# A change to a kernel

A Trainium2 kernel in Tile for eight cores. Each change is traced through the code before it is run; then its result is given, and at the end why.

## The inputs

From the reference program:

~~~python
kernel_name = 'mk_seq_preln_d1_jaxref_r4_da95c1'
_drawn_inputs = setup_float32
def setup_float32(seed: int=0):
    np.random.seed(seed)
    _w = jnp.asarray
    def _L0_attn_setup():
        import jax, jax.numpy as jnp
        import numpy as np
        B, S, D = (4, 512, 256)
        key = jax.random.key(0)
        k1, k2, k3, k4 = jax.random.split(key, 4)
        x = jax.random.normal(k1, (B, S, D), dtype=jnp.float32)
        Qw = jax.random.normal(k2, (D, D), dtype=jnp.float32) / 40
        Kw = jax.random.normal(k3, (D, D), dtype=jnp.float32) / 40
        Vw = jax.random.normal(k4, (D, D), dtype=jnp.float32) / 40
        return {'x': x, 'Qw': Qw, 'Kw': Kw, 'Vw': Vw}
    _L0_attn_in = _L0_attn_setup()
    def _L0_ffn_setup():
        import jax, jax.numpy as jnp
        import numpy as np
        D_IN, D_H, D_OUT = (256, 256, 256)
        D_MOE = 1024
        N_EXPERTS = 8
        TOP_K = 2
        key = jax.random.key(0)
        ks = jax.random.split(key, 10)
        s = lambda d: 1.0 / np.sqrt(d)
        x = jax.random.normal(ks[0], (2, 512, D_IN), dtype=jnp.float32)
        W_in = jax.random.normal(ks[1], (D_IN, D_H), dtype=jnp.float32) * s(D_IN)
        b_in = jnp.zeros((D_H,), jnp.float32)
        W_gate = jax.random.normal(ks[2], (D_H, N_EXPERTS), dtype=jnp.float32) * s(D_H)
        b_gate = jnp.zeros((N_EXPERTS,), jnp.float32)
        W1 = jax.random.normal(ks[3], (N_EXPERTS, D_H, D_MOE), dtype=jnp.float32) * s(D_H)
        b1 = jnp.zeros((N_EXPERTS, D_MOE), jnp.float32)
        W2 = jax.random.normal(ks[4], (N_EXPERTS, D_MOE, D_H), dtype=jnp.float32) * s(D_MOE)
        b2 = jnp.zeros((N_EXPERTS, D_H), jnp.float32)
        W_out = jax.random.normal(ks[5], (D_H, D_OUT), dtype=jnp.float32) * s(D_H)
        b_out = jnp.zeros((D_OUT,), jnp.float32)
        return {'x': x, 'W_in': W_in, 'b_in': b_in, 'W_gate': W_gate, 'b_gate': b_gate, 'W1': W1, 'b1': b1, 'W2': W2, 'b2': b2, 'W_out': W_out, 'b_out': b_out}
    _L0_ffn_in = _L0_ffn_setup()
    _d = {'L0_attn_x': _L0_attn_in['x'], 'L0_attn_Qw': _L0_attn_in['Qw'], 'L0_attn_Kw': _L0_attn_in['Kw'], 'L0_attn_Vw': _L0_attn_in['Vw'], 'L0_ffn_W_in': _L0_ffn_in['W_in'], 'L0_ffn_b_in': _L0_ffn_in['b_in'], 'L0_ffn_W_gate': _L0_ffn_in['W_gate'], 'L0_ffn_b_gate': _L0_ffn_in['b_gate'], 'L0_ffn_W1': _L0_ffn_in['W1'], 'L0_ffn_b1': _L0_ffn_in['b1'], 'L0_ffn_W2': _L0_ffn_in['W2'], 'L0_ffn_b2': _L0_ffn_in['b2'], 'L0_ffn_W_out': _L0_ffn_in['W_out'], 'L0_ffn_b_out': _L0_ffn_in['b_out']}
    _x0 = _d['L0_attn_x']
    _d['L0_attn_x'] = jax.random.normal(jax.random.fold_in(jax.random.key(0), 1), (1, 4096, 256), dtype=_x0.dtype)
    del _x0
    return _d
def setup_float32(seed=0):
    import zlib
    import numpy as np
    out = dict(_drawn_inputs(seed))
    spreads = {'L0_ffn_b_in': (0.0, 0.1),
     'L0_ffn_b_gate': (0.0, 0.1),
     'L0_ffn_b1': (0.0, 0.1),
     'L0_ffn_b2': (0.0, 0.1),
     'L0_ffn_b_out': (0.0, 0.1)}
    factors = {}
    for name, (base, spread) in spreads.items():
        noise = np.random.default_rng([zlib.crc32(name.encode()), seed]).standard_normal(out[name].shape)
        drawn = base * np.exp(spread * noise) if base else spread * noise
        out[name] = jnp.asarray(drawn.astype(out[name].dtype))
    for name, factor in factors.items():
        out[name] = (out[name] * factor).astype(out[name].dtype)
    return out
def setup_inputs():
    return {k: jnp.asarray(v).astype(jnp.bfloat16) for k, v in setup_float32(0).items()}
~~~

## The kernel

This version passes the check below. Parts that the changes do not touch are left out, as marked.

~~~python
import itertools
import ml_dtypes
import numpy as np
from concourse import bass, mybir
BF = mybir.dt.bfloat16
F32 = mybir.dt.float32
ACT = mybir.ActivationFunctionType
ALU = mybir.AluOpType
AX = mybir.AxisListType
ENG = mybir.EngineType
D = 256
NE = 8
CAP = 96
EPS = 1e-5
LIMIT = 95
SAFE = 60.0
def input_shard_spec():
    return {}
def run(*gens):
    for g in gens:
        for _ in g:
            pass
def weave(main, side, ratio, lead=0.0):
    credit = -lead * ratio
    for _ in main:
        credit += ratio
        while credit >= 1:
            credit -= 1
            next(side, None)
    for _ in side:
        pass
def chained(*gs):
    for g in gs:
        yield from g
def alternate(a, b):
    live = [a, b]
    while live:
        for g in list(live):
            if next(g, "end") == "end":
                live.remove(g)
            else:
                yield
def kernel(tc, ins, outs):
# ... lines 44 to 54 left out
    with (
        tc.tile_pool(name="const", bufs=1) as cpool,
        tc.tile_pool(name="big", bufs=1) as big,
        tc.tile_pool(name="work", bufs=2) as work,
        tc.tile_pool(name="work4", bufs=4) as work4,
        tc.tile_pool(name="slowp", bufs=1) as slowp,
        tc.tile_pool(name="ps", bufs=8, space=bass.MemoryType.PSUM) as psp,
        tc.manual_schedule(engines={ENG.PE, ENG.Activation, ENG.DVE, ENG.Pool, ENG.SP}),
    ):
        def bank(dt=F32):
            n = 512 if dt == F32 else 1024
            return psp.tile([128, n], dt, tag="bank", name="bank")
        mask = cpool.tile([128, 16], BF, name="mask")
        xo = cpool.tile([128, 4, D], BF, name="xo")
        wq = cpool.tile([128, 2, D], BF, name="wq")
        wk = cpool.tile([128, 2, D], BF, name="wk")
        winT = cpool.tile([128, 2, D], BF, name="winT")
        wv = cpool.tile([128, 2, D], BF, name="wv")
        win = cpool.tile([128, 2, D], BF, name="win")
        wout = cpool.tile([128, 2, D], BF, name="wout")
        wg = cpool.tile([128, 2, NE], BF, name="wg")
        b1r = cpool.tile([64, 128], BF, name="b1r")
        b2 = cpool.tile([NE, D], BF, name="b2")
        bin_c = cpool.tile([128, 2], BF, name="bin_c")
        bin_b = cpool.tile([128, D], BF, name="bin_b")
        bout_b = cpool.tile([128, D], BF, name="bout_b")
        bg_b = cpool.tile([128, NE], BF, name="bg_b")
        xa = [big.tile([128, 4, D + 8], BF, name=f"xa{g}") for g in range(8)]
        xT = [big.tile([128, 2, 512], BF, name=f"xT{g}") for g in range(8)]
        w1 = [big.tile([128, 2, 1024], BF, name=f"w1_{e}") for e in range(NE)]
        w2 = [big.tile([128, 8, D], BF, name=f"w2_{e}") for e in range(NE)]
        def two(ap):
            return ap.rearrange("(c p) n -> p c n", p=128)
        def load_xa(eng, g):
            eng.dma_start(out=xa[g][:, :, 0:D], in_=x2d[512 * g : 512 * (g + 1), :].rearrange("(j p) d -> p j d", p=128))
        def load_xT(g):
            nc.sync.dma_start_transpose(out=xT[g][:], in_=x2d[512 * g : 512 * (g + 1), :])
# ... lines 92 to 103 left out
        ident = cpool.tile([128, 128], BF, name="ident")
        identf = cpool.tile([128, 128], F32, name="identf")
        upp = cpool.tile([128, 128], BF, name="upp")
        onesb = cpool.tile([128, 128], BF, name="onesb")
        cen = cpool.tile([128, 2, D], BF, name="cen")
        meanf = cpool.tile([128, 128], F32, name="meanf")
        iot = cpool.tile([128, CAP], BF, name="iot")
        epsc = cpool.tile([128, 1], F32, name="epsc")
        nc.vector.memset(epsc[:], EPS)
        nc.vector.memset(onesb[:], 1.0)
        nc.vector.memset(cen[:], -1.0 / D)
        nc.vector.memset(meanf[:], 1.0 / D)
        nc.gpsimd.affine_select(out=ident[:], in_=onesb[:], pattern=[[-1, 128]], compare_op=ALU.is_equal, fill=0.0, base=0, channel_multiplier=1)
        for c in range(2):
            nc.vector.tensor_scalar(out=cen[:, c, c * 128 : (c + 1) * 128], in0=ident[:], scalar1=-1.0 / D, scalar2=None, op0=ALU.add)
        gpid = nc.gpsimd.partition_id()
        pbuf = []
        for i in range(8):
            t = big.tile([128, 256], BF, name=f"pb{i}")
            if i:
                nc.gpsimd.memset(t[:, 0 : 16 * i], 0.0)
            pbuf.append(t)
        load_xa(nc.gpsimd, 2)
        nc.gpsimd.dma_start(out=mask[:], in_=mk_d[bass.ds(gpid, 1), :, :].rearrange("r k q -> (r k) q"))
        for g in range(3, 8):
            load_xa(nc.gpsimd, g)
        qidx = cpool.tile([128, 4], F32, name="qidx")
        nc.gpsimd.affine_select(out=upp[:], in_=onesb[:], pattern=[[1, 128]], compare_op=ALU.is_gt, fill=0.0, base=0, channel_multiplier=-1)
        nc.gpsimd.iota(iot[:], pattern=[[1, CAP]], base=1, channel_multiplier=0, allow_small_or_imprecise_dtypes=True)
        if LIMIT < CAP:
            nc.gpsimd.memset(iot[:, LIMIT:], 999.0)
        nc.gpsimd.tensor_copy(out=identf[:], in_=ident[:])
        iow = cpool.tile([128, 32], F32, name="iow")
        nc.gpsimd.iota(iow[:], pattern=[[1, 32]], base=1, channel_multiplier=0, allow_small_or_imprecise_dtypes=True)
        thr = cpool.tile([128, 6], F32, name="thr")
        nc.gpsimd.iota(thr[:], pattern=[[32, 6]], base=LIMIT, channel_multiplier=0, allow_small_or_imprecise_dtypes=True)
        nc.sync.dma_start(out=wv[:], in_=two(ins["L0_attn_Vw"][:, :]))
        nc.sync.dma_start_transpose(out=winT[:], in_=ins["L0_ffn_W_in"][:, :])
# ... lines 142 to 157 left out
        def var256(st, n, pool, tagp, eng=nc.vector):
            dd = pool.tile([128, n], F32, name=tagp + "dd")
            vv = pool.tile([128, n], F32, name=tagp + "vv")
            eng.tensor_tensor(out=dd[:], in0=st[:, :, 1], in1=st[:, :, 4], op=ALU.subtract)
            eng.tensor_tensor(out=vv[:], in0=st[:, :, 2], in1=st[:, :, 5], op=ALU.add)
            eng.tensor_tensor(out=dd[:], in0=dd[:], in1=dd[:], op=ALU.mult)
            if eng is nc.vector:
                eng.scalar_tensor_tensor(out=vv[:], in0=dd[:], scalar=64.0, in1=vv[:], op0=ALU.mult, op1=ALU.add)
            else:
                eng.tensor_scalar(out=dd[:], in0=dd[:], scalar1=64.0, scalar2=None, op0=ALU.mult)
                eng.tensor_tensor(out=vv[:], in0=dd[:], in1=vv[:], op=ALU.add)
            return vv
        A = cpool.tile([128, 2, D], BF, name="A")
        qT = cpool.tile([128, 2, 512], BF, name="qT")
        qmax = cpool.tile([128, 1], F32, name="qmax")
        bad = cpool.tile([128, 1], mybir.dt.int32, name="bad")
        oslow = cpool.tile([128, 4, D + 1], F32, name="oslow")
        def bound():
            sq = cpool.tile([128, 2, 512], BF, name="sq")
            nc.gpsimd.tensor_tensor(out=sq[:, :, 0:256], in0=qT[:, :, 0:256], in1=qT[:, :, 0:256], op=ALU.mult)
            yield
            nc.gpsimd.tensor_tensor(out=sq[:, 0, 256:512], in0=qT[:, 0, 256:512], in1=qT[:, 0, 256:512], op=ALU.mult)
            nc.vector.tensor_tensor(out=sq[:, 1, 256:512], in0=qT[:, 1, 256:512], in1=qT[:, 1, 256:512], op=ALU.mult)
            yield
            ps = bank()
            for c in range(2):
                nc.tensor.matmul(ps[:], lhsT=onesb[:], rhs=sq[:, c, :], start=(c == 0), stop=(c == 1))
            nc.vector.tensor_reduce(out=qmax[:], in_=ps[:], axis=AX.X, op=ALU.max)
            nc.vector.tensor_scalar(out=bad[:], in0=qmax[:], scalar1=(SAFE / 16.0) ** 2, scalar2=0.0, op0=ALU.is_le, op1=ALU.is_equal)
            yield
        def slow_attention():
            sa = slowp.tile([128, 2048], F32, tag="sa", name="sa")
            sb = slowp.tile([128, 4096], BF, tag="sb", name="sb")
            kio = sa[:, 0:512]
            s = sa[:, 512:1024]
            xk = sb[:, 0:1024].rearrange("p (j d) -> p j d", j=4)
            xn = sb[:, 1024:2052].rearrange("p (j d) -> p j d", j=4)
            xnT = sb[:, 2064:3088].rearrange("p (c n) -> p c n", c=2)
            pe = sb[:, 0:512]
            tp = bank(BF)
            sp = bank()
            op = bank()
            pT = sb[:, 512:1024]
            qg = slowp.tile([128, 4], F32, name="qg")
            mrun = slowp.tile([128, 4], F32, name="mrun")
            nc.gpsimd.iota(kio, pattern=[[1, 512]], base=0, channel_multiplier=0, allow_small_or_imprecise_dtypes=True)
            nc.vector.tensor_copy(out=qg[:], in_=qidx[:])
            nc.vector.memset(mrun[:], -1e30)
            nc.vector.memset(oslow[:], 0.0)
            with tc.For_i(0, 4096, 512) as k0:
                nc.sync.dma_start(out=xk, in_=x2d[bass.ds(k0, 512), :].rearrange("(j p) d -> p j d", p=128))
                st = slowp.tile([128, 4, 6], F32, name="sts")
                for j in range(4):
                    nc.vector.bn_stats(out=st[:, j, :], in_=xk[:, j, :])
                vv = var256(st, 4, slowp, "sl")
                rs = slowp.tile([128, 4], F32, name="rss")
                me = slowp.tile([128, 4], F32, name="mes")
                nc.scalar.activation(out=rs[:], in_=vv[:], func=ACT.Ln, bias=epsc[:], scale=1.0 / D)
                nc.scalar.activation(out=rs[:], in_=rs[:], func=ACT.Exp, scale=-0.5)
                nc.vector.tensor_tensor(out=me[:], in0=st[:, :, 1], in1=st[:, :, 4], op=ALU.add)
                nc.vector.tensor_scalar(out=me[:], in0=me[:], scalar1=0.5, scalar2=None, op0=ALU.mult)
                nc.vector.memset(xn[:, :, D : D + 1], 1.0)
                for j in range(4):
                    nc.vector.tensor_scalar(out=xn[:, j, 0:D], in0=xk[:, j, :], scalar1=me[:, j : j + 1], scalar2=rs[:, j : j + 1], op0=ALU.subtract, op1=ALU.mult)
                for c in range(2):
                    for j in range(4):
                        nc.tensor.transpose(tp[:, c * 512 + j * 128 : c * 512 + (j + 1) * 128], xn[:, j, c * 128 : (c + 1) * 128], ident[:])
                nc.vector.tensor_copy(out=sb[:, 2064:3088], in_=tp[:])
                for t in range(4):
                    for c in range(2):
                        nc.tensor.matmul(sp[:], lhsT=qT[:, c, t * 128 : (t + 1) * 128], rhs=xnT[:, c, :], start=(c == 0), stop=(c == 1))
                    nc.vector.tensor_scalar(out=s, in0=kio, scalar1=qg[:, t : t + 1], scalar2=-1e30, op0=ALU.is_gt, op1=ALU.mult)
                    nc.vector.tensor_tensor(out=s, in0=s, in1=sp[:], op=ALU.add)
                    mn = slowp.tile([128, 1], F32, name="mn")
                    cr = slowp.tile([128, 1], F32, name="cr")
                    nc.vector.tensor_reduce(out=mn[:], in_=s, axis=AX.X, op=ALU.max)
                    nc.vector.tensor_tensor(out=mn[:], in0=mn[:], in1=mrun[:, t : t + 1], op=ALU.max)
                    nc.vector.tensor_tensor(out=cr[:], in0=mrun[:, t : t + 1], in1=mn[:], op=ALU.subtract)
                    nc.vector.tensor_copy(out=mrun[:, t : t + 1], in_=mn[:])
                    nc.scalar.activation(out=cr[:], in_=cr[:], func=ACT.Exp)
                    nc.vector.tensor_scalar(out=s, in0=s, scalar1=mn[:], scalar2=None, op0=ALU.subtract)
                    nc.scalar.activation(out=pe, in_=s, func=ACT.Exp)
                    for j in range(4):
                        nc.tensor.transpose(tp[:, j * 128 : (j + 1) * 128], pe[:, j * 128 : (j + 1) * 128], ident[:])
                    nc.vector.tensor_copy(out=pT, in_=tp[:, 0:512])
                    for j in range(4):
                        nc.tensor.matmul(op[:, 0 : D + 1], lhsT=pT[:, j * 128 : (j + 1) * 128], rhs=xn[:, j, :], start=(j == 0), stop=(j == 3))
                    nc.vector.scalar_tensor_tensor(out=oslow[:, t, :], in0=oslow[:, t, :], scalar=cr[:], in1=op[:, 0 : D + 1], op0=ALU.mult, op1=ALU.add)
                nc.vector.tensor_scalar(out=qg[:], in0=qg[:], scalar1=-512.0, scalar2=None, op0=ALU.add)
        ALLE = (ENG.PE, ENG.Activation, ENG.DVE, ENG.Pool, ENG.SP)
        def guard_softmax():
            r = nc.values_load(bad[0:1, 0:1], engines=ALLE, min_val=0, max_val=1)
            with tc.If(r != 0):
                slow_attention()
                for t in range(2):
                    nc.vector.tensor_copy(out=opsum[t][:, 0 : D + 1], in_=oslow[:, t, :])
        def guard_merge(h):
            r = nc.vector.value_load(bad[0:1, 0:1], min_val=0, max_val=1)
            with tc.If(r != 0):
                for i in range(2):
                    nc.vector.tensor_copy(out=opsum[2 * h + i][:, 0 : D + 1], in_=oslow[:, 2 * h + i, :])
        def make_A():
            wqT = cpool.tile([128, 2, D], BF, name="wqT")
            wkTc = cpool.tile([128, 2, D], BF, name="wkTc")
            kp = bank()
            qp = bank(BF)
            for m in range(2):
                for c in range(2):
                    nc.tensor.matmul(kp[:, m * D : (m + 1) * D], lhsT=wk[:, c, m * 128 : (m + 1) * 128], rhs=cen[:, c, :], start=(c == 0), stop=(c == 1))
            for c in range(2):
                for m in range(2):
                    nc.tensor.transpose(qp[:, m * D + c * 128 : m * D + (c + 1) * 128], wq[:, c, m * 128 : (m + 1) * 128], ident[:])
            nc.scalar.mul(out=wkTc[:].rearrange("p c n -> p (c n)"), in_=kp[:], mul=1.0 / 16.0)
            nc.vector.tensor_copy(out=wqT[:].rearrange("p c n -> p (c n)"), in_=qp[:, 0:512])
            yield
            aps = bank()
            for m in range(2):
                for c in range(2):
                    nc.tensor.matmul(aps[:, m * D : (m + 1) * D], lhsT=wqT[:, c, m * 128 : (m + 1) * 128], rhs=wkTc[:, c, :], start=(c == 0), stop=(c == 1))
            nc.scalar.copy(out=A[:].rearrange("p c n -> p (c n)"), in_=aps[:])
            yield
        xn = cpool.tile([128, 4, D], BF, name="xno")
        xnT = cpool.tile([128, 2, 512], BF, name="xnoT")
        def own(h):
            st = work.tile([128, 2, 6], F32, name="sto")
            for i in range(2):
                nc.vector.bn_stats(out=st[:, i, :], in_=xo[:, 2 * h + i, :])
            yield
            eng = nc.vector
            vv = var256(st, 2, work, "o")
            me = work.tile([128, 2], F32, name="meo")
            rs = work.tile([128, 2], F32, name="rso")
            nmr = work.tile([128, 2], F32, name="nmr")
            nc.scalar.activation(out=rs[:], in_=vv[:], func=ACT.Ln, bias=epsc[:], scale=1.0 / D)
            eng.tensor_tensor(out=me[:], in0=st[:, :, 1], in1=st[:, :, 4], op=ALU.add)
            nc.scalar.activation(out=rs[:], in_=rs[:], func=ACT.Exp, scale=-0.5)
            eng.tensor_scalar(out=me[:], in0=me[:], scalar1=0.5, scalar2=None, op0=ALU.mult)
            if h == 0:
                nc.vector.scalar_tensor_tensor(out=nmr[:], in0=me[:], scalar=-1.0, in1=rs[:], op0=ALU.mult, op1=ALU.mult)
            yield
            if h:
                yield
            i = 2 * h
            eng.tensor_scalar(out=xn[:, i, :], in0=xo[:, i, :], scalar1=me[:, 0:1], scalar2=rs[:, 0:1], op0=ALU.subtract, op1=ALU.mult)
            if h:
                eng.tensor_scalar(out=xn[:, i + 1, :], in0=xo[:, i + 1, :], scalar1=me[:, 1:2], scalar2=rs[:, 1:2], op0=ALU.subtract, op1=ALU.mult)
            else:
                nc.scalar.activation(out=xn[:, i + 1, :], in_=xo[:, i + 1, :], func=ACT.Identity, scale=rs[:, 1:2], bias=nmr[:, 1:2])
            yield
            if h:
                yield
            tps = bank(BF)
            for i in range(2):
                for c in range(2):
                    nc.tensor.transpose(tps[:, c * 256 + i * 128 : c * 256 + (i + 1) * 128], xn[:, 2 * h + i, c * 128 : (c + 1) * 128], ident[:])
            lo, hi = 256 * h, 256 * h + 256
            nc.vector.tensor_copy(out=xnT[:, 0, lo:hi], in_=tps[:, 0:256])
            nc.scalar.copy(out=xnT[:, 1, lo:hi], in_=tps[:, 256:512])
            yield
            if h:
                yield
            qps = bank()
            for m in range(2):
                for c in range(2):
                    nc.tensor.matmul(qps[:, m * 256 : (m + 1) * 256], lhsT=A[:, c, m * 128 : (m + 1) * 128], rhs=xnT[:, c, lo:hi], start=(c == 0), stop=(c == 1))
            nc.vector.tensor_copy(out=qT[:, 0, lo:hi], in_=qps[:, 0:256])
            nc.scalar.copy(out=qT[:, 1, lo:hi], in_=qps[:, 256:512])
            yield
        opsum = {}
        rs_g = [None] * 8
        lr_g = [None] * 8
        var_g = [None] * 8
        def stats(g):
            st = work.tile([128, 4, 6], F32, name="st")
            for j in range(4):
                nc.vector.bn_stats(out=st[:, j, :], in_=xa[g][:, j, 0:D])
                if j == 1:
                    yield
            yield
            var_g[g] = var256(st, 4, cpool, f"s{g}", nc.gpsimd if g in (2, 3) else nc.vector)
            yield
        def scales(g):
            ln = work.tile([128, 4], F32, name="ln")
            rs = cpool.tile([128, 4], F32, name=f"rs{g}")
            lr = cpool.tile([128, 4], F32, name=f"lr{g}")
            rs_g[g] = rs
            lr_g[g] = lr
            nc.scalar.activation(out=ln[:], in_=var_g[g][:], func=ACT.Ln, bias=epsc[:], scale=1.0 / D)
            nc.scalar.activation(out=rs[:], in_=ln[:], func=ACT.Exp, scale=-0.5)
            nc.scalar.mul(out=lr[:], in_=ln[:], mul=-0.5)
            nc.scalar.activation(out=xa[g][:, :, D : D + 1], in_=ln[:].unsqueeze(2), func=ACT.Exp, scale=0.5)
        def attention(h, lag=3):
            nkb = 16 * (h + 1)
            q = []
            def pv(kb, p, off0):
                g, j = divmod(kb, 4)
                for i in range(2):
                    t = 2 * h + i
                    if kb >= 8 * (t + 1):
                        continue
                    if kb == 0:
                        opsum[t] = bank()
                    off = off0[i]
                    nc.tensor.matmul(
                        opsum[t][:, 0 : D + 1],
                        lhsT=p[:, off : off + 128],
                        rhs=xa[g][:, j, 0 : D + 1],
                        start=(kb == 0),
                        stop=(kb == 8 * t + 7),
                    )
            for kb in range(nkb):
                g, j = divmod(kb, 4)
                rk = kb - 16 * h
                sp = bank()
                if rk < 0:
                    lo, n = 0, 256
                    p = work4.tile([128, 256], BF, name="pfull", bufs=5)
                    rel = 0
                    off0 = (0, 128)
                else:
                    lo, n = 16 * rk, 256 - 16 * rk
                    p = pbuf[rk % 8]
                    base = 128 * (rk // 8)
                    rel = lo - base
                    off0 = (0 - base, 128 - base)
                for c in range(2):
                    nc.tensor.matmul(
                        sp[:, 0:n],
                        lhsT=xT[g][:, c, j * 128 : (j + 1) * 128],
                        rhs=qT[:, c, 256 * h + lo : 256 * h + 256],
                        start=(c == 0),
                        stop=(c == 1),
                        skip_group_check=True,
                    )
                    if c == 0 and rk >= 0:
                        nc.tensor.matmul(sp[:, 0:16], lhsT=ident[:], rhs=mask[:], start=False, stop=False, skip_group_check=True)
                if rs_g[g] is None:
                    scales(g)
                nc.scalar.activation(out=p[:, rel : rel + n], in_=sp[:, 0:n], func=ACT.Exp, scale=rs_g[g][:, j : j + 1], bias=lr_g[g][:, j : j + 1])
                q.append((kb, p, off0))
                if len(q) > lag:
                    pv(*q.pop(0))
                yield
            while q:
                pv(*q.pop(0))
                yield
        wvc = cpool.tile([128, 2, D], BF, name="wvc")
        winc = cpool.tile([128, 2, D], BF, name="winc")
        wgc = cpool.tile([128, 2, NE], F32, name="wgc")
        gb = cpool.tile([128, NE], F32, name="gb")
        b1T = cpool.tile([128, 64], F32, name="b1T")
        def prep_weights():
            for src, dst in ((wv, wvc), (win, winc)):
                ps = bank()
                for m in range(2):
                    for c in range(2):
                        nc.tensor.matmul(ps[:, m * D : (m + 1) * D], lhsT=cen[:, c, m * 128 : (m + 1) * 128], rhs=src[:, c, :], start=(c == 0), stop=(c == 1))
                nc.vector.tensor_copy(out=dst[:, 0, :], in_=ps[:, 0:D])
                nc.scalar.copy(out=dst[:, 1, :], in_=ps[:, D : 2 * D])
                yield
            wgf = cpool.tile([128, 2, NE], F32, name="wgf")
            ps = bank()
            for m in range(2):
                for c in range(2):
                    nc.tensor.matmul(ps[:, m * NE : (m + 1) * NE], lhsT=winT[:, c, m * 128 : (m + 1) * 128], rhs=wg[:, c, :], start=(c == 0), stop=(c == 1))
            nc.scalar.copy(out=wgf[:].rearrange("p c n -> p (c n)"), in_=ps[:, 0 : 2 * NE])
            yield
            yield
            ps = bank()
            for c in range(2):
                nc.tensor.matmul(ps[:, 0:NE], lhsT=meanf[:], rhs=wgf[:, c, :], start=(c == 0), stop=(c == 1))
            for c in range(2):
                nc.vector.tensor_tensor(out=wgc[:, c, :], in0=wgf[:, c, :], in1=ps[:, 0:NE], op=ALU.subtract)
            yield
            binr = cpool.tile([128, 2, 128], BF, name="binr")
            for c in range(2):
                nc.gpsimd.tensor_copy(out=binr[:, c, :], in_=bin_c[:, c : c + 1].broadcast_to([128, 128]))
            ps = bank()
            for c in range(2):
                nc.tensor.matmul(ps[:, 0:NE], lhsT=binr[:, c, :], rhs=wg[:, c, :], start=(c == 0), stop=(c == 1))
            nc.vector.tensor_tensor(out=gb[:], in0=ps[:, 0:NE], in1=bg_b[:], op=ALU.add)
            yield
            ps = bank(BF)
            nc.tensor.transpose(ps[:, 0:64], b1r[:], ident[0:64, 0:64])
            nc.vector.tensor_copy(out=b1T[:], in_=ps[:, 0:64])
            yield
        x2 = cpool.tile([128, 4, D], F32, name="x2")
        tt = cpool.tile([128, 4, D], BF, name="tt")
        routed = {}
        posk = cpool.tile([128, 4, NE], F32, name="posk")
        gatek = cpool.tile([128, 4, NE], BF, name="gatek")
        nmax = cpool.tile([128, 2, 2], F32, name="nmax")
        nwin = cpool.tile([128, 2], mybir.dt.int32, name="nwin")
        def chain(h):
            x2Tf = work.tile([128, 2, 2, 128], F32, name="x2Tf")
            x2Tb = work.tile([128, 2, 2, 128], BF, name="x2Tb")
            st = work.tile([128, 2, 6], F32, name="st2")
            lg = work.tile([128, 2, NE], F32, name="lg")
            rden = work.tile([128, 2], F32, name="rden")
# ... lines 457 to 459 left out
            for i in range(2):
                t = 2 * h + i
                ob = work4.tile([128, D], BF, name="ob")
                if i == 0:
                    nc.scalar.copy(out=ob[:], in_=opsum[t][:, 0:D])
                else:
                    nc.vector.tensor_copy(out=ob[:], in_=opsum[t][:, 0:D])
# ... lines 467 to 470 left out
            for i in range(2):
# ... lines 472 to 474 left out
                oT = work4.tile([128, 2, 128], BF, name="oT")
                if i == 0:
                    nc.vector.tensor_copy(out=oT[:].rearrange("p c n -> p (c n)"), in_=tp[:, 0:256])
                else:
                    nc.scalar.copy(out=oT[:].rearrange("p c n -> p (c n)"), in_=tp[:, 0:256])
                oTs.append(oT)
            yield
            for i in range(2):
                t = 2 * h + i
                yp = bank()
                for c in range(2):
                    nc.tensor.matmul(yp[:, 0:D], lhsT=oTs[i][:, c, :], rhs=wvc[:, c, :], start=(c == 0), stop=(c == 1))
                nc.vector.scalar_tensor_tensor(out=x2[:, t, :], in0=yp[:, 0:D], scalar=rden[:, i : i + 1], in1=xo[:, t, :], op0=ALU.mult, op1=ALU.add)
            yield
            for i in range(2):
                t = 2 * h + i
                xp = bank()
                for c in range(2):
                    nc.tensor.transpose(xp[:, c * 128 : (c + 1) * 128], x2[:, t, c * 128 : (c + 1) * 128], identf[:])
                nc.vector.bn_stats(out=st[:, i, :], in_=x2[:, t, :])
                nc.scalar.copy(out=x2Tf[:, i].rearrange("p c n -> p (c n)"), in_=xp[:, 0:256])
            vv = var256(st, 2, work, "p")
            rs = work.tile([128, 2], F32, name="rs2")
            nc.scalar.activation(out=rs[:], in_=vv[:], func=ACT.Ln, bias=epsc[:], scale=1.0 / D)
            nc.scalar.activation(out=rs[:], in_=rs[:], func=ACT.Exp, scale=-0.5)
            nc.gpsimd.tensor_copy(out=x2Tb[:], in_=x2Tf[:])
            for i in range(2):
                t = 2 * h + i
                nc.gpsimd.tensor_tensor(out=x2[:, t, :], in0=x2[:, t, :], in1=bout_b[:], op=ALU.add)
            yield
            lp = bank()
# ... lines 506 to 508 left out
            for i in range(2):
                nc.vector.scalar_tensor_tensor(out=lg[:, i, :], in0=lp[:, i * NE : (i + 1) * NE], scalar=rs[:, i : i + 1], in1=gb[:], op0=ALU.mult, op1=ALU.add)
            m8 = work.tile([128, 2, NE], F32, name="m8")
            ex = work.tile([128, 2, NE], F32, name="ex")
            sel = work.tile([128, 2, NE], BF, name="sel")
            for i in range(2):
                nc.vector.max(out=m8[:, i, :], in_=lg[:, i, :])
            for i in range(2):
                nc.vector.tensor_scalar(out=sel[:, i, :], in0=lg[:, i, :], scalar1=m8[:, i, 1:2], scalar2=None, op0=ALU.is_ge)
            for i in range(2):
                nc.vector.tensor_scalar(out=ex[:, i, :], in0=lg[:, i, :], scalar1=m8[:, i, 0:1], scalar2=None, op0=ALU.subtract)
            nc.scalar.activation(out=ex[:], in_=ex[:], func=ACT.Exp)
            yield
            pp = bank()
# ... lines 523 to 533 left out
            pos = posk[:, 2 * h : 2 * h + 2, :]
            nc.vector.scalar_tensor_tensor(out=pos, in0=pp[:, 0 : 2 * NE].rearrange("p (i e) -> p i e", i=2), scalar=1.0, in1=sel[:], op0=ALU.add, op1=ALU.mult)
            nc.vector.tensor_reduce(out=nmax[:, h, :], in_=pp[:, 2 * NE : 3 * NE].rearrange("p (g e) -> p g e", g=2), axis=AX.X, op=ALU.max)
            if h == 1:
                count_windows()
            P = slowp.tile([128, 2, NE, CAP], BF, name="P")
            PK = slowp.tile([128, 2, NE * CAP], BF, name="PK")
            gate = gatek[:, 2 * h : 2 * h + 2, :]
            kept = work.tile([128, 2, NE], BF, name="kept")
            den = work.tile([128, 2], F32, name="den")
            for i in range(2):
# ... lines 545 to 549 left out
                )
                nc.vector.scalar_tensor_tensor(out=tt[:, 2 * h + i, :], in0=tps[i][:, 0:D], scalar=rs[:, i : i + 1], in1=bin_b[:], op0=ALU.mult, op1=ALU.add)
                yield
            nc.vector.tensor_tensor(out=ex[:], in0=ex[:], in1=sel[:], op=ALU.mult)
            nc.vector.tensor_reduce(out=den[:], in_=ex[:], axis=AX.X, op=ALU.add)
            nc.vector.reciprocal(out=den[:], in_=den[:])
            for k in range(2):
                nc.vector.tensor_scalar(out=gate[:, k, :], in0=ex[:, k, :], scalar1=den[:, k : k + 1], scalar2=None, op0=ALU.mult)
            for i in range(2):
                nc.vector.scalar_tensor_tensor(out=kept[:, i, :], in0=pos[:, i, :], scalar=float(LIMIT), in1=gate[:, i, :], op0=ALU.is_le, op1=ALU.mult)
            for i in range(2):
                for lo, hi, at in ((0, 64, 0), (64, 96, 512)):
                    w = hi - lo
                    nc.gpsimd.tensor_tensor(
                        out=PK[:, i, at : at + NE * w].rearrange("p (e s) -> p e s", e=NE),
                        in0=P[:, i, :, lo:hi],
                        in1=gate[:, i, :].unsqueeze(2).broadcast_to([128, NE, w]),
                        op=ALU.mult,
                    )
                nc.gpsimd.tensor_copy(out=PK[:, i, 512:768].rearrange("p (e s) -> p e s", e=NE)[:, :, 31:32], in_=kept[:, i, :].unsqueeze(2))
            yield
            tg = work.tile([128, 2, NE * CAP], BF, name="tg")
            nn = 4 * CAP
            for g in range(2):
                for c in range(2):
# ... lines 575 to 585 left out
                    else:
                        nc.scalar.copy(out=tg[:, c, g * nn : (g + 1) * nn], in_=ps[:, 0:nn])
                yield
            routed[h] = [tg]
            G = work.tile([128, 6, 2, 128], BF, name="G")
# ... lines 591 to 593 left out
            gT = work.tile([NE, 256], BF, name="gT")
# ... lines 595 to 605 left out
        def overflow(g):
            r = nc.values_load(nwin[0:1, g : g + 1], engines=ALLE, min_val=0, max_val=6)
            with tc.If(r != 0):
                posw = slowp.tile([128, 4, 4], F32, name="posw")
# ... lines 610 to 613 left out
                eb = slowp.tile([128, D], BF, name="ebw")
                sa = slowp.tile([128, 4096], BF, tag="sa", name="sa")
                sb = slowp.tile([128, 4096], BF, tag="sb", name="sb")
# ... lines 617 to 690 left out
        def count_windows():
            cw = work.tile([128, 4, 6], F32, name="cw")
            cs = work.tile([128, 2, 2], F32, name="cs")
            nc.vector.tensor_tensor(
                out=cw[:],
                in0=thr[:].unsqueeze(1).broadcast_to([128, 4, 6]),
                in1=nmax[:].rearrange("p h g -> p (h g)").unsqueeze(2).broadcast_to([128, 4, 6]),
                op=ALU.is_lt,
            )
            nc.vector.tensor_reduce(out=cs[:].rearrange("p h g -> p (h g)"), in_=cw[:], axis=AX.X, op=ALU.add)
            nc.vector.tensor_tensor(out=nwin[:], in0=cs[:, 0, :], in1=cs[:, 1, :], op=ALU.max)
        mine = [big.tile([128, 2, D], BF, name=f"mine{h}") for h in range(2)]
        hid = [big.tile([128, 8, CAP], BF, name=f"hid{e}") for e in range(NE)]
        nb1T = cpool.tile([128, 64], F32, name="nb1T")
        nact = [4 if e in (5, 6) else 3 for e in range(NE)]
        def prep_hidden():
            nc.gpsimd.tensor_scalar(out=nb1T[:], in0=b1T[:], scalar1=-1.0, scalar2=None, op0=ALU.mult)
            for e in range(NE):
                nc.gpsimd.memset(hid[e][:, 0 : nact[e], LIMIT:CAP], 0.0)
                nc.gpsimd.memset(hid[e][:, nact[e] :, LIMIT:CAP], 0.0)
                nc.gpsimd.tensor_copy(out=hid[e][:, nact[e] :, CAP - 1 : CAP], in_=b1T[:, 8 * e + nact[e] : 8 * e + 8].unsqueeze(2))
        def experts(h):
            tg = routed[h][0]
            mo = []
            hts = {}
            def s1(e):
                hT = hid[e]
                hts[e] = hT
                for half in range(2):
# ... lines 720 to 731 left out
                    for mm in range(min(na, 4)):
                        m = half * 4 + mm
                        nc.scalar.activation(out=hT[:, m, 0:LIMIT], in_=hp[:, mm * CAP : mm * CAP + LIMIT], func=ACT.Relu, bias=b1T[:, e * 8 + m : e * 8 + m + 1])
                    m0 = max(na, 0)
                    if m0 < 4:
# ... lines 737 to 743 left out
            def start_mo():
                gT = routed[h][1]
                mo.append(bank())
                for c in range(2):
                    nc.tensor.matmul(mo[0][:, c * 256 : (c + 1) * 256], lhsT=b2[:, c * 128 : (c + 1) * 128], rhs=gT[:], start=(c == 0), stop=False, skip_group_check=True)
            def evac(kk, ep):
                eb = work4.tile([128, D], BF, name="eb")
                if kk % 2 == 0:
                    nc.scalar.copy(out=eb[:], in_=ep[:, 0:D])
                else:
                    nc.vector.tensor_copy(out=eb[:], in_=ep[:, 0:D])
                return eb
            def combine(kk, eb, last=False):
                G = routed[h][2]
                for c in range(2):
                    nc.tensor.matmul(
                        mo[0][:, c * 256 : (c + 1) * 256],
                        lhsT=eb[:, c * 128 : (c + 1) * 128],
                        rhs=G[:, kk].rearrange("p i s -> p (i s)"),
                        start=False,
                        stop=(last and c == 1),
                        skip_group_check=True,
                    )
            def s2main(pr):
                ep = bank()
                for m in range(8):
                    for j in range(2):
                        e = 2 * pr + j
                        nc.tensor.matmul(ep[64 * j : 64 * j + 64, 0:D], lhsT=hts[e][:, m, 0:64], rhs=w2[e][:, m, :], start=(m == 0), stop=(m == 7))
                return evac(pr, ep)
            def s2rem(qd):
                ep = bank()
                for m in range(8):
                    for j in range(4):
                        e = 4 * qd + j
                        nc.tensor.matmul(ep[32 * j : 32 * j + 32, 0:D], lhsT=hts[e][:, m, 64:96], rhs=w2[e][:, m, :], start=(m == 0), stop=(m == 7), tile_position=(0, 32 * j))
                return evac(4 + qd, ep)
            s1(0)
            yield
            s1(1)
            yield
            s1(2)
            yield
            e0 = s2main(0)
            yield
            s1(3)
            yield
            start_mo()
            combine(0, e0)
            s1(4)
            yield
            e1 = s2main(1)
            yield
            r0 = s2rem(0)
            yield
            s1(5)
            combine(1, e1)
            yield
            s1(6)
            combine(4, r0)
            yield
            e2 = s2main(2)
            yield
            s1(7)
            if h == 0:
                overflow(0)
# ... lines 810 to 821 left out
            mT = work.tile([128, 2, 256], BF, name="mT")
            nc.vector.tensor_copy(out=mT[:, 0, :], in_=mo[0][:, 0:256])
            nc.scalar.copy(out=mT[:, 1, :], in_=mo[0][:, 256:512])
            yield
            for i in range(2):
                t = 2 * h + i
                yp = bank()
                for c in range(2):
                    nc.tensor.matmul(yp[:, 0:D], lhsT=mT[:, c, i * 128 : (i + 1) * 128], rhs=wout[:, c, :], start=(c == 0), stop=(c == 1))
                nc.vector.tensor_tensor(out=mine[h][:, i, :], in0=yp[:, 0:D], in1=x2[:, t, :], op=ALU.add)
            yield
        def gather(h):
            ev = slowp.tile([128, 2, 8, D], BF, tag="sa" if h == 0 else "sb", name=f"every{h}")
# ... lines 835 to 837 left out
                    incs.append(
                        cc.remote_dma_broadcast_einops(
                            ev[:, i],
                            mine[h][:, i, :],
                            remote_sem=cc.sems[i],
                            repeat="R p f -> S p R f",
                        )
                    )
                for i in range(2):
                    cc.wait_inc(cc.sems[i], incs[i], acquire=[ev[:, i]])
            for i in range(2):
                t = 2 * h + i
                eng = nc.sync if i == 0 or h == 0 else nc.scalar
                eng.dma_start(
                    out=out[0, 1024 * t : 1024 * (t + 1), :].rearrange("(p r) d -> p r d", r=8),
                    in_=ev[:, i],
                )
        def keep_warm(n, w=512):
            ps = bank()
            for _ in range(n):
                nc.tensor.matmul(ps[:, 0:w], lhsT=onesb[:], rhs=cen[:].rearrange("p c n -> p (c n)")[:, 0:w], start=True, stop=True)
        a, o, o1, s0, s1 = make_A(), own(0), own(1), stats(0), stats(1)
        next(a)
        next(o)
        next(o)
        next(a)
        keep_warm(3)
        next(o)
        next(s0)
        next(o)
        keep_warm(2, 256)
        next(s0)
        next(o)
        keep_warm(3, 256)
        next(s0)
        sb = bound()
        next(sb)
        side = chained(s1, stats(2), stats(3), o1, prep_weights(), sb)
        att1 = attention(1)
        for ratio, steps in ((1.3, attention(0)), (2.0, itertools.islice(att1, 5))):
            credit = 0.0
            for _ in steps:
                credit += ratio
                while credit >= 1:
                    credit -= 1
                    next(side, None)
        run(side)
        guard_softmax()
        prep_hidden()
        c0, s4 = chain(0), stats(4)
        next(c0)
        next(s4)
        next(s4)
        weave(att1, alternate(c0, chained(s4, stats(5), stats(6), stats(7))), 0.9)
        c1 = chain(1)
        next(c1)
        e0, e1 = experts(0), experts(1)
        n = 0
        credit = 0.0
        for _ in e0:
            n += 1
            credit += 0.85
            while credit >= 1:
                credit -= 1
                next(c1, None)
            if n == 16:
                break
        run(c1)
        tail = 0
        for _ in e0:
            tail += 1
            if tail <= 3:
                next(e1)
        gather(0)
        run(e1)
        gather(1)
~~~

## The check

Each version is built for the chip and then run in the instruction-level simulator with its race detector on. The run must end, and the outputs must be finite and agree with the reference within bounds. A version can fail by a data race, a semaphore race, a deadlock, NaN or inf, wrong values, a read of memory that it has not written, or a refusal by the build. The simulator fills memory that was never written with NaN and refuses most reads of bytes that still belong to an earlier tile. Tile gives a tile its slot at its first write; tiles of one tag take their slots in the order in which the code first writes them, while other ready work may be reordered; a deadlock over slots is found when the kernel is built. The race detector takes semaphore waits and drains, with what follows from them, as order. Queue order serves between TensorE's matmuls and transposes, except in the row-tile case below; on another engine it does not order a compute instruction's write after an earlier compute instruction's read, whatever the distance. It also counts as data races, when nothing orders them, two engines on one PSUM bank and 32-partition quadrant, reads included; two matmuls from different row tiles of one tiling mode into one bank and quadrant; and two Pool instructions in which different Q7 cores both read or both write the same 16 partitions, the cores being counted from each operand's start partition. A wait on an engine's compute instruction covers its earlier compute instructions. Most reads of SBUF or PSUM bytes last written under another tensor's name are refused, padding included.

## Change 1, to the kernel above

~~~diff
--- before.py
+++ after.py
@@ -274,35 +274,48 @@
             for m in range(2):
                 for c in range(2):
                     nc.tensor.matmul(aps[:, m * D : (m + 1) * D], lhsT=wqT[:, c, m * 128 : (m + 1) * 128], rhs=wkTc[:, c, :], start=(c == 0), stop=(c == 1))
+            yield
             nc.scalar.copy(out=A[:].rearrange("p c n -> p (c n)"), in_=aps[:])
             yield
         xn = cpool.tile([128, 4, D], BF, name="xno")
         xnT = cpool.tile([128, 2, 512], BF, name="xnoT")
-        def own(h):
+        sm = cpool.tile([128, 2], F32, name="sm")
+        nm = cpool.tile([128, 2], F32, name="nm")
+        ss = cpool.tile([128, 2], F32, name="ss")
+        rs1 = cpool.tile([128, 2], F32, name="rso1")
+        def late_sums():
+            for i in range(2):
+                nc.scalar.activation(out=xn[:, 2 + i, :], in_=xo[:, 2 + i, :], func=ACT.Identity, accum_out=sm[:, i : i + 1])
+            nc.gpsimd.tensor_scalar(out=nm[:], in0=sm[:], scalar1=-1.0 / D, scalar2=None, op0=ALU.mult)
+        def late_square(i):
+            nc.scalar.activation(out=xn[:, 2 + i, :], in_=xo[:, 2 + i, :], func=ACT.Square, bias=nm[:, i : i + 1], accum_out=ss[:, i : i + 1])
+        def late_rs():
+            nc.scalar.activation(out=rs1[:], in_=ss[:], func=ACT.Ln, bias=epsc[:], scale=1.0 / D)
+            nc.scalar.activation(out=rs1[:], in_=rs1[:], func=ACT.Exp, scale=-0.5)
+        def early():
             st = work.tile([128, 2, 6], F32, name="sto")
             for i in range(2):
-                nc.vector.bn_stats(out=st[:, i, :], in_=xo[:, 2 * h + i, :])
-            yield
-            eng = nc.vector
+                nc.vector.bn_stats(out=st[:, i, :], in_=xo[:, i, :])
+            yield
             vv = var256(st, 2, work, "o")
             me = work.tile([128, 2], F32, name="meo")
             rs = work.tile([128, 2], F32, name="rso")
             nmr = work.tile([128, 2], F32, name="nmr")
             nc.scalar.activation(out=rs[:], in_=vv[:], func=ACT.Ln, bias=epsc[:], scale=1.0 / D)
-            eng.tensor_tensor(out=me[:], in0=st[:, :, 1], in1=st[:, :, 4], op=ALU.add)
+            nc.vector.tensor_tensor(out=me[:], in0=st[:, :, 1], in1=st[:, :, 4], op=ALU.add)
             nc.scalar.activation(out=rs[:], in_=rs[:], func=ACT.Exp, scale=-0.5)
-            eng.tensor_scalar(out=me[:], in0=me[:], scalar1=0.5, scalar2=None, op0=ALU.mult)
+            nc.vector.tensor_scalar(out=me[:], in0=me[:], scalar1=0.5, scalar2=None, op0=ALU.mult)
+            nc.vector.scalar_tensor_tensor(out=nmr[:], in0=me[:], scalar=-1.0, in1=rs[:], op0=ALU.mult, op1=ALU.mult)
+            yield
+            nc.vector.tensor_scalar(out=xn[:, 0, :], in0=xo[:, 0, :], scalar1=me[:, 0:1], scalar2=rs[:, 0:1], op0=ALU.subtract, op1=ALU.mult)
+            nc.scalar.activation(out=xn[:, 1, :], in_=xo[:, 1, :], func=ACT.Identity, scale=rs[:, 1:2], bias=nmr[:, 1:2])
+            yield
+        def own(h):
             if h == 0:
-                nc.vector.scalar_tensor_tensor(out=nmr[:], in0=me[:], scalar=-1.0, in1=rs[:], op0=ALU.mult, op1=ALU.mult)
-            yield
-            if h:
-                yield
-            i = 2 * h
-            eng.tensor_scalar(out=xn[:, i, :], in0=xo[:, i, :], scalar1=me[:, 0:1], scalar2=rs[:, 0:1], op0=ALU.subtract, op1=ALU.mult)
-            if h:
-                eng.tensor_scalar(out=xn[:, i + 1, :], in0=xo[:, i + 1, :], scalar1=me[:, 1:2], scalar2=rs[:, 1:2], op0=ALU.subtract, op1=ALU.mult)
+                yield from early()
             else:
-                nc.scalar.activation(out=xn[:, i + 1, :], in_=xo[:, i + 1, :], func=ACT.Identity, scale=rs[:, 1:2], bias=nmr[:, 1:2])
+                for i in range(2):
+                    nc.vector.tensor_scalar(out=xn[:, 2 + i, :], in0=xo[:, 2 + i, :], scalar1=nm[:, i : i + 1], scalar2=rs1[:, i : i + 1], op0=ALU.add, op1=ALU.mult)
             yield
             if h:
                 yield
@@ -344,7 +357,7 @@
             lr_g[g] = lr
             nc.scalar.activation(out=ln[:], in_=var_g[g][:], func=ACT.Ln, bias=epsc[:], scale=1.0 / D)
             nc.scalar.activation(out=rs[:], in_=ln[:], func=ACT.Exp, scale=-0.5)
-            nc.scalar.mul(out=lr[:], in_=ln[:], mul=-0.5)
+            nc.gpsimd.tensor_scalar(out=lr[:], in0=ln[:], scalar1=-0.5, scalar2=None, op0=ALU.mult)
             nc.scalar.activation(out=xa[g][:, :, D : D + 1], in_=ln[:].unsqueeze(2), func=ACT.Exp, scale=0.5)
         def attention(h, lag=3):
             nkb = 16 * (h + 1)
@@ -412,8 +425,7 @@
                 for m in range(2):
                     for c in range(2):
                         nc.tensor.matmul(ps[:, m * D : (m + 1) * D], lhsT=cen[:, c, m * 128 : (m + 1) * 128], rhs=src[:, c, :], start=(c == 0), stop=(c == 1))
-                nc.vector.tensor_copy(out=dst[:, 0, :], in_=ps[:, 0:D])
-                nc.scalar.copy(out=dst[:, 1, :], in_=ps[:, D : 2 * D])
+                nc.vector.tensor_copy(out=dst[:].rearrange("p c n -> p (c n)"), in_=ps[:])
                 yield
             wgf = cpool.tile([128, 2, NE], F32, name="wgf")
             ps = bank()
@@ -859,20 +871,25 @@
         a, o, o1, s0, s1 = make_A(), own(0), own(1), stats(0), stats(1)
         next(a)
         next(o)
+        late_sums()
         next(o)
         next(a)
         keep_warm(3)
         next(o)
+        next(a)
+        late_square(0)
         next(s0)
         next(o)
         keep_warm(2, 256)
+        late_square(1)
+        late_rs()
         next(s0)
         next(o)
         keep_warm(3, 256)
         next(s0)
+        next(o1)
         sb = bound()
-        next(sb)
-        side = chained(s1, stats(2), stats(3), o1, prep_weights(), sb)
+        side = chained(s1, o1, stats(2), stats(3), sb, prep_weights())
         att1 = attention(1)
         for ratio, steps in ((1.3, attention(0)), (2.0, itertools.islice(att1, 5))):
             credit = 0.0
~~~

### Trace

1. The diff, hunk by hunk:
- `make_A`: a `yield` is inserted between the `aps` matmuls and `nc.scalar.copy(out=A...)`.
- New const tiles `sm`, `nm`, `ss` and `rs1`, each [128, 2] F32. `late_sums`, `late_square` and `late_rs` use ScalarE and Pool on `xo[:, 2:4]`, writing `xn[:, 2:4]` as scratch.
- `own` is split: the statistics and normalisation of half 0 move into the generator `early()`. Half 1 gets two `tensor_scalar` calls from `nm` and `rs1`.
- `scales`: `lr` moves from ScalarE to Pool.
- `prep_weights`: two evacuations of `ps` become one VectorE copy of 512 columns.
- Driver: calls to the late helpers, one more `next(a)`, a new `next(o1)`, `next(sb)` removed, and `side` reordered.

2. `make_A`. It now has three yields: after `wqT`, after the `aps` matmuls, and after the copy to `A`. The driver calls `next(a)` three times: at the start, after the second `next(o)`, and after the third `next(o)`. The third call issues `nc.scalar.copy(out=A...)`, so `A` is written. No piece of `make_A` is left unissued.

3. The late statistics. `late_sums` sums each row of `xo[:, 2 + i, :]` into `sm[:, i]` through the accumulator output. Pool then writes `nm = -sm/256`, which is minus the mean. `late_square(i)` computes Square(x + nm) and accumulates 256 times the variance in `ss[:, i]`. `late_rs` takes Ln(ss/256 + eps) and Exp(-0.5·), giving 1/std. The Trainium skill states that ScalarE evaluates `func(scale * in + bias)` and that its accumulator adds the fp32 results along the free dimension, so the algebra holds. `nm`, `sm` and `ss` are in SBUF, which Pool may read. Both columns of `ss` are written (i=0 and i=1) before `late_rs` reads them.

4. Is the scratch use of `xn[:, 2:4]` harmful? `late_sums` writes it, `late_square` overwrites it, and `own(1)` finally writes `(x + nm) * rs1` there. The first transpose of those rows comes in a later piece of `own(1)`. All three writes are under one tile name, and Tile generates the waits between ScalarE and VectorE. The final contents are the normalised rows.

5. Generator `o`, counted by hand. The old `own(0)` had five yields: after `bn_stats`, after `nmr`, after `xn`, after the `tps` copies, and after the `qT` copies. The driver made five `next(o)` calls, one per piece. In the new version `early()` has three yields:
- after `bn_stats`;
- after `nc.vector.scalar_tensor_tensor(out=nmr[:]...)`;
- after `nc.scalar.activation(out=xn[:, 1, :]...)`.
After `yield from early()`, `own` reaches the unchanged `yield` that follows the if/else. That is a fourth, empty stop. The `tps` copies end at a fifth and the `qT` copies at a sixth.

6. How many `next(o)` calls does the new driver make? In order: one before `late_sums()`, one after it, one after `keep_warm(3)`, one after the first `next(s0)`, and one after the second `next(s0)`. That is five. Trips:
- Call 1 issues `bn_stats`.
- Call 2 issues var, `rs`, `me` and `nmr`.
- Call 3 issues `xn[:, 0]` and `xn[:, 1]`.
- Call 4 resumes `early()`, which ends, and stops at the bare `yield` with nothing issued.
- Call 5 issues the transposes and the copies to `xnT[:, :, 0:256]`.
The piece holding `qps = bank()` and `nc.vector.tensor_copy(out=qT[:, 0, lo:hi], ...)` with lo=0, hi=256 would need call 6.

7. Does anything else resume `o`? `side = chained(s1, o1, stats(2), stats(3), sb, prep_weights())` holds `o1`, not `o`. `run(side)` therefore does not reach it, and no later driver line names `o`. A generator that is dropped issues no more instructions. `own(1)` writes only `qT[:, :, 256:512]`. No other printed line writes `qT`, so columns 0 to 255 have no writer.

8. Who reads those bytes first? `attention(0)` at kb=0 has rk=0, lo=0, n=256, and issues a matmul with `rhs=qT[:, c, 256 * h + lo : 256 * h + 256]`, which is `qT[:, c, 0:256]`. This runs in the first trip of the loop, before `credit` has advanced `side` at all. Not even the other half of `qT` has been written at that point. Middle trip kb=8 reads columns 128 to 255 and last trip kb=15 reads 240 to 255, all unwritten. `bound` also reads `qT[:, :, 0:256]` later.

9. `own(1)`. `next(o1)` issues the two `tensor_scalar` calls after `late_rs`, so `rs1` and `nm` exist. The rest (tps, qps) runs inside `side`, where `chained` exhausts it. The half-1 queries are complete by `run(side)`. `attention(1)` takes its first five trips after the first `attention(0)` loop; `s1` has three pieces and `o1` few, and 1.3 per trip over more than sixteen trips covers them.

10. `sb` in `side`. Its removed early `next(sb)` is replaced by running after `o1`, so all its reads of `qT` follow the `own(1)` writes. The half-0 columns still have no writer.

11. `scales`: Pool reads `ln` and writes `lr`, both in SBUF, and the ScalarE Exp of the scores in `attention` takes `lr` as bias, ordered by Tile. `prep_weights`: one VectorE read of a 512-column fp32 bank into 512 bf16 elements of `dst`; the shapes agree and both halves are written. These close.

12. Weighing. The added const tiles are a few bytes per partition. The other hunks hold up. The miscounted yield is certain on every schedule: the sixth piece of `own(0)` is never issued, so the first score matmul of `attention(0)` reads query columns that nothing wrote. NaN would follow downstream, but the unwritten read is met first. The forecast is a failure by reading never-written memory.

Verdict before the run: it reads memory that it has not written, or goes out of bounds (chance of passing: 3 in 100).

### Result

The version read memory that it had not written, or went out of bounds.

~~~text
concourse.bass_interp.WorkerFailure: Worker process crashed during simulation: 1 (exit code 1), 2 (exit code 1), 3 (exit code 1), 4 (exit code 1), 5 (exit code 1), 6 (exit code 1), 7 (exit code 1), 8 (exit code 1)
Worker 1 raised RuntimeError: Attempt to read data for sbuf tensor qT_254 (id: 73) accessed memory that's uninitialized
(The other workers' errors are in this exception's `raised`, and on stderr.)
~~~

## Trying a fix

Steps 5 to 7 found it: the bare stop after `early()` consumes call 4 of five, so `qT[:, :, 0:256]` is never written. Worker 1's uninitialized `qT_254` is that tile, `qT`. Dropping `early()`'s last `yield` restores five stops and keeps every moved instruction.

~~~diff
--- before.py
+++ after.py
@@ -310,5 +310,4 @@
             nc.vector.tensor_scalar(out=xn[:, 0, :], in0=xo[:, 0, :], scalar1=me[:, 0:1], scalar2=rs[:, 0:1], op0=ALU.subtract, op1=ALU.mult)
             nc.scalar.activation(out=xn[:, 1, :], in_=xo[:, 1, :], func=ACT.Identity, scale=rs[:, 1:2], bias=nmr[:, 1:2])
-            yield
         def own(h):
             if h == 0:
~~~

Call 3 now issues the normalised rows, call 4 the transposes, call 5 the `qT` writes, after `A` is copied. The reordered `side` needs ten steps for `var_g[2]`; eight trips at 1.3 give exactly ten before kb=8, and fifteen cover the thirteen for `var_g[3]` before kb=12. No tile is added. The remaining risk is a fault hidden behind the crash, in the accumulator statistics or bank order; it looks small. Chance of passing: 88 in 100.

The patched version passed the check.

The pass confirms that the extra stop was the fault: the `qT` columns are written and every check is met, though the patched version was not run on a chip. The patch cures it and gives up only an empty stop, no part of the change. A sixth `next(o)` before `attention(0)` would also issue the `qT` copies in time; it was not run. The hunks passed together; no run tested one alone.

## Why change 1 failed

The deciding rule comes from the code: a generator issues only the instructions that its resumptions reach. Before the change `own(0)` had five pieces for the driver's five `next(o)` calls, which protected the `qT` copies in the last piece. A chip would be harmed too, since the program lacks the writes and half of the queries would be stale SBUF bytes (not run).

The trace in hindsight. Steps 5 to 8 decided it and hold. In step 8 the loop body adds to `credit` only after the first trip of `attention(0)` has issued its matmuls, and the one earlier `next(o1)` issued only the two `tensor_scalar` calls, so no column of `qT` was written by then. The result confirms the forecast about `qT`; the patched version keeps the late statistics, the Pool `lr` and the reordered `side`.

To carry over. When a stepped generator is split with `yield from`, recount its yields, including one at the inner generator's end next to one in the caller, against the driver's fixed number of `next` calls.
